# A change to a kernel

A Trainium2 kernel in Tile for eight cores. Each change is traced through the code before it is run; then its result is given, and at the end why.

## The inputs

From the reference program:

~~~python
kernel_name = 'mk_flamingo_gated_d1_seqx_r4_9af99c'
~~~

The reference program's inputs, by name, type and shape, before any split over the cores:

~~~text
x: bfloat16 [8, 256, 256]
ctx_1024: bfloat16 [8, 120, 256]
g_xattn: bfloat16 [1]
g_ffn: bfloat16 [1]
L0_xattn_W: bfloat16 [256, 256]
L0_xattn_b: bfloat16 [256]
L0_ffn_expert_sel: bfloat16 [64, 256]
L0_ffn_keys: bfloat16 [64, 256, 128]
L0_ffn_values: bfloat16 [64, 128, 256]
~~~

## The kernel

This version passes the check below.

~~~python
from concourse import bass, mybir
from concourse.kernels.custom_comms.operand import get_peer_info
from concourse.libnrt import PhysicalAddress
from concourse.replica_groups import logical_to_physical_core_id
BF = mybir.dt.bfloat16
F32 = mybir.dt.float32
I32 = mybir.dt.int32
ALU = mybir.AluOpType
ACT = mybir.ActivationFunctionType
AX = mybir.AxisListType
ENG = mybir.EngineType
E = 64
C = 16
MC = 120
NS = 16
NSB = 64
T = 2
NB = E // 4
EPS = 1e-5
def input_shard_spec():
    return {
        "x": (("core_a", "core_b", "hbm"), None, None),
        "ctx_1024": (("core_a", "core_b", "hbm"), None, None),
    }
def core_address(logical, node):
    return PhysicalAddress.from_phys(logical_to_physical_core_id(logical, node), node_id=node)
def kernel(tc, ins, outs):
    nc = tc.nc
    x_d, ctx_d = ins["x"], ins["ctx_1024"]
    gx_d, gf_d = ins["g_xattn"], ins["g_ffn"]
    W_d, b_d = ins["L0_xattn_W"], ins["L0_xattn_b"]
    sel_d, keys_d, val_d = ins["L0_ffn_expert_sel"], ins["L0_ffn_keys"], ins["L0_ffn_values"]
    out = outs[0]
    V, A, P, G = nc.vector, nc.scalar, nc.tensor, nc.gpsimd
    with tc.sbuf_pool(name="sb", bufs=1) as sb, tc.psum_pool(name="ps", bufs=6) as ps, tc.psum_pool(name="pacc", bufs=1) as pacc, tc.manual_schedule():
        def st(name, shape, dt=F32):
            return sb.tile(shape, dt, name=name)
        def pt(shape, dt=F32):
            return ps.tile(shape, dt, name="w")
        x = st("x", [128, T, 256], BF)
        cx = st("cx", [MC, 384], BF)
        Wt = st("W", [128, 2, 256], BF)
        sel = st("sel", [E, 256], BF)
        bcol = st("bcol", [128, 2], BF)
        g2 = st("g2", [128, 2], BF)
        keys = st("keys", [128, E, 256], BF)
        vals = st("vals", [128, E, 256], BF)
        A.dma_start(out=x[:], in_=x_d[0].rearrange("(t p) d -> p t d", p=128))
        EC = 8
        def load_keys(c):
            es = slice(c * EC, (c + 1) * EC)
            nc.sync.dma_start(out=keys[:, es], in_=keys_d[es].rearrange("e (p two) f -> p e (two f)", two=2))
        def load_vals(c):
            es = slice(c * EC, (c + 1) * EC)
            nc.sync.dma_start(out=vals[:, es], in_=val_d[es].rearrange("e f v -> f e v"))
        nc.sync.dma_start(out=cx[:, :256], in_=ctx_d[0])
        nc.sync.dma_start(out=Wt[:], in_=W_d.rearrange("(k p) q -> p k q", p=128))
        nc.sync.dma_start(out=sel[:], in_=sel_d[:, :])
        with nc.allow_non_contiguous_dma(reason="small"):
            nc.sync.dma_start(out=bcol[:], in_=b_d.rearrange("(k p) -> p k", p=128))
        load_keys(0)
        with nc.allow_non_contiguous_dma(reason="small"):
            nc.sync.dma_start(out=g2[:, 0:1], in_=gx_d.rearrange("(o i) -> o i", o=1).to_broadcast([128, 1]))
            nc.sync.dma_start(out=g2[:, 1:2], in_=gf_d.rearrange("(o i) -> o i", o=1).to_broadcast([128, 1]))
        for c in range(1, E // EC):
            load_keys(c)
        for c in range(E // EC):
            load_vals(c)
        ones = st("ones", [128, 128], BF)
        V.memset(ones[:], 1.0)
        mhalf = st("mhalf", [128, T])
        V.memset(mhalf[:], -0.5)
        warm = st("warm", [128, 1])
        V.memset(warm[:], 0.0)
        A.activation(warm[:], warm[:], ACT.Exp)
        pi = st("pi", [128, 1], I32)
        G.iota(pi[:], pattern=[[0, 1]], base=0, channel_multiplier=1)
        ident = st("ident", [128, 128], BF)
        G.affine_select(out=ident[:], in_=ones[:], compare_op=ALU.is_equal, fill=0.0, base=0, pattern=[[-1, 128]], channel_multiplier=1)
        U = st("U", [128, 128], BF)
        G.affine_select(out=U[:], in_=ones[:], compare_op=ALU.is_ge, fill=0.0, base=0, pattern=[[1, 128]], channel_multiplier=-1)
        ioc = st("ioc", [128, C, E], BF)
        G.iota(ioc[:], pattern=[[1, C], [0, E]], base=1, channel_multiplier=0, allow_small_or_imprecise_dtypes=True)
        pq = st("pq", [128, 2], I32)
        V.tensor_scalar(pq[:, 0:1], pi[:], 15, None, ALU.bitwise_and)
        V.tensor_scalar(pq[:, 1:2], pi[:], 16, None, ALU.bitwise_and)
        pf = st("pf", [128, 2])
        cidx = st("cidx", [128, 2])
        V.tensor_copy(pf[:], pq[:])
        V.tensor_scalar(pf[:, 1:2], pf[:, 1:2], 1.0 / 16.0, None, ALU.mult)
        V.tensor_scalar(pf[:, 0:1], pf[:, 0:1], 301.0, None, ALU.add)
        V.tensor_tensor(cidx[:, 1:2], pf[:, 0:1], pf[:, 1:2], ALU.mult)
        V.tensor_tensor(cidx[:, 0:1], pf[:, 0:1], cidx[:, 1:2], ALU.subtract)
        V.tensor_scalar(cidx[:], cidx[:], -300.0, None, ALU.add)
        hS = st("hS", [128, NS // 4, 640], BF)
        G.memset(hS[:].rearrange("p a b -> p (a b)").bitcast(F32), 0.0)
        wide = ones[:].unsqueeze(1).to_broadcast([128, 4, 128])
        def keep_warm(n):
            pw = pt([128, 4, 128])
            for _ in range(n):
                P.matmul(pw[:], lhsT=ones[:], rhs=wide, start=True, stop=True)
        st1 = st("st1", [128, T, 6])
        mv1 = st("mv1", [128, T, 2])
        r1 = st("r1", [128, T])
        wsum = st("wsum", [128, 2])
        junk = st("junk", [128, 2, 256], BF)
        Wc = st("Wc", [128, 2, 256], BF)
        ctxT = st("ctxT", [128, 2, MC], BF)
        xT = st("xT", [128, 2, T, 128], BF)
        ssum = st("ssum", [E, 1])
        selc = st("selc", [E, 256])
        selh = st("selh", [E, 2, 256], BF)
        keep_warm(4)
        pctx = pt([128, 2, MC], BF)
        for k in range(2):
            P.transpose(pctx[:, k, :], cx[:, k * 128:(k + 1) * 128], ident[:MC, :MC])
        pxT = pt([128, 2, T, 128], BF)
        for t in range(T):
            for k in range(2):
                P.transpose(pxT[:, k, t, :], x[:, t, k * 128:(k + 1) * 128], ident[:])
        A.activation(junk[:, 0, :], Wt[:, 0, :], ACT.Copy, scale=-1.0 / 256.0, accum_out=wsum[:, 0:1])
        V.tensor_reduce(wsum[:, 1:2], Wt[:, 1, :], axis=AX.X, op=ALU.add)
        V.tensor_scalar(wsum[:, 1:2], wsum[:, 1:2], -1.0 / 256.0, None, ALU.mult)
        V.tensor_scalar(Wc[:, 0, :], Wt[:, 0, :], wsum[:, 0:1], None, ALU.add)
        V.tensor_scalar(Wc[:, 1, :], Wt[:, 1, :], wsum[:, 1:2], None, ALU.add)
        A.copy(ctxT[:], pctx[:])
        A.activation(junk[:E, 1, :], sel[:], ACT.Copy, scale=-1.0 / 256.0, accum_out=ssum[:])
        A.copy(xT[:], pxT[:])
        for t in range(T):
            V.bn_stats(st1[:, t, :], x[:, t, :])
        for t in range(T):
            V.bn_aggr(mv1[:, t, :], st1[:, t, :])
        G.tensor_scalar(r1[:], mv1[:, :, 1], EPS, None, ALU.add)
        G.tensor_tensor(r1[:], r1[:], mhalf[:], ALU.pow)
        V.tensor_scalar(selc[:], sel[:], ssum[:], 0.5, ALU.add, ALU.mult)
        pM = pt([128, 2, MC])
        for k in range(2):
            for h in range(2):
                P.matmul(pM[:, k, :], lhsT=Wc[:, h, k * 128:(k + 1) * 128], rhs=ctxT[:, h, :], start=(h == 0), stop=(h == 1))
        pcb = pt([128, MC])
        for h in range(2):
            P.matmul(pcb[:], lhsT=bcol[:, h:h + 1].to_broadcast([128, 128]), rhs=ctxT[:, h, :], start=(h == 0), stop=(h == 1))
        M = st("M", [128, 2, MC], BF)
        A.activation(M[:], pM[:], ACT.Copy, scale=-1.0)
        cb = st("cb", [128, MC])
        A.copy(cb[:], pcb[:])
        V.tensor_copy(selh[:, 0, :], selc[:])
        V.tensor_tensor(selh[:, 1, :], selc[:], selh[:, 0, :], ALU.subtract)
        psc = []
        for t in range(T):
            p_ = pt([128, MC])
            for k in range(2):
                P.matmul(p_[:], lhsT=xT[:, k, t, :], rhs=M[:, k, :], start=(k == 0), stop=(k == 1))
            psc.append(p_)
        pat = [pacc.tile([128, 512], F32, name=f"pat{t}") for t in range(T)]
        for t in range(T):
            P.matmul(pat[t][:, :256], lhsT=ident[:], rhs=x[:, t, :], start=True, stop=False)
        th = st("th", [128, 2])
        A.activation(th[:], g2[:], ACT.Tanh)
        psel = pt([128, 2, 2, E], BF)
        for i in range(2):
            for k in range(2):
                P.transpose(psel[:, k, i, :], selh[:, i, k * 128:(k + 1) * 128], ident[:E, :E])
        selT = st("selT", [128, 2, 2, E], BF)
        A.copy(selT[:], psel[:])
        pcs = pt([MC, E])
        n = 0
        for k in range(2):
            for i in range(2):
                P.matmul(pcs[:], lhsT=ctxT[:, k, :], rhs=selT[:, k, i, :], start=(n == 0), stop=(n == 3))
                n += 1
        nz = st("nz", [128, T, MC])
        nmx = st("nmx", [128, T])
        pe = st("pe", [128, T, MC])
        sume = st("sume", [128, T])
        pn = st("pn", [128, T, MC], BF)
        pTs = st("pTs", [MC, T, 128], BF)
        st2 = st("st2", [128, T, 6])
        mv2 = st("mv2", [128, T, 2])
        r2 = st("r2", [128, T])
        nb2 = st("nb2", [128, T])
        t8 = st("t8", [128, T, 8])
        mask = st("mask", [128, T, E], BF)
        gate = st("gate", [128, T, E], BF)
        posm = st("posm", [128, T, E], BF)
        xg = st("xg", [128, T, 256], BF)
        S = st("S", [128, T, C, E], BF)
        xs = st("xs", [128, 2, E, T, C], BF)
        x2 = st("x2", [128, T, 256])
        for t in range(T):
            V.scalar_tensor_tensor(nz[:, t, :], psc[t][:], r1[:, t:t + 1], cb[:], ALU.mult, ALU.subtract)
            V.tensor_reduce(nmx[:, t:t + 1], nz[:, t, :], axis=AX.X, op=ALU.min)
            A.activation(pe[:, t, :], nz[:, t, :], ACT.Exp, bias=nmx[:, t:t + 1], scale=-1.0, accum_out=sume[:, t:t + 1])
        for t in range(T):
            for k in range(2):
                for i in range(2):
                    P.matmul(pat[t][:, 256:320], lhsT=xT[:, k, t, :], rhs=selT[:, k, i, :], start=False, stop=False)
        V.reciprocal(sume[:, 0:1], sume[:, 0:1])
        V.tensor_scalar(pn[:, 0, :], pe[:, 0, :], sume[:, 0:1], th[:, 0:1], ALU.mult, ALU.mult)
        V.tensor_copy(cx[:, 256:320], pcs[:])
        V.reciprocal(sume[:, 1:2], sume[:, 1:2])
        V.tensor_scalar(pn[:, 1, :], pe[:, 1, :], sume[:, 1:2], th[:, 0:1], ALU.mult, ALU.mult)
        V.tensor_tensor(cx[:, 320:384], pcs[:], cx[:, 256:320], ALU.subtract)
        for t in range(T):
            p_ = pt([MC, 128], BF)
            P.transpose(p_[:], pn[:, t, :], ident[:])
            A.copy(pTs[:, t], p_[:])
        for t in range(T):
            P.matmul(pat[t][:, :320], lhsT=pTs[:, t, :], rhs=cx[:, :320], start=False, stop=False)
            P.matmul(pat[t][:, 256:320], lhsT=pTs[:, t, :], rhs=cx[:, 320:384], start=False, stop=True)
        rep = st("rep", [128, E, T, C], BF)
        G.tensor_copy(rep[:], ident[:].rearrange("p (t e) -> p e t", t=T).unsqueeze(3).to_broadcast([128, E, T, C]))
        ibl = st("ibl", [128, T, NSB])
        ibl1 = st("ibl1", [128, T, NSB])
        for t in range(T):
            for u in range(T):
                G.iota(ibl[u * E:(u + 1) * E, t], pattern=[[1, NSB]], base=0 if t == u else -1000, channel_multiplier=0, allow_small_or_imprecise_dtypes=True)
        G.tensor_scalar(ibl1[:], ibl[:], 1.0, None, ALU.add)
        Ls = st("Ls", [128, 128], BF)
        G.affine_select(out=Ls[:].rearrange("p (a e) -> p a e", a=2), in_=ones[:].rearrange("p (a e) -> p a e", a=2), compare_op=ALU.is_gt, fill=0.0, base=0, pattern=[[0, 2], [1, E]], channel_multiplier=-1)
        kk = st("kk", [128, 7])
        G.iota(kk[:], pattern=[[16, 7]], base=16, channel_multiplier=0, allow_small_or_imprecise_dtypes=True)
        ones7 = st("ones7", [128, 7])
        G.memset(ones7[:], 1.0)
        neg16 = st("neg16", [128, 128], BF)
        G.memset(neg16[:], -16.0)
        ecb = st("ecb", [128, 1], BF)
        G.iota(ecb[:], pattern=[[0, 1]], base=0, channel_multiplier=1, allow_small_or_imprecise_dtypes=True)
        mdup = st("mdup", [128, T, 2, E], BF)
        ppos = [None, None]
        def top4(t):
            V.tensor_scalar(mask[:, t, :], pat[t][:, 256:320], t8[:, t, 3:4], None, ALU.is_ge)
            ppos[t] = pt([128, E])
            P.matmul(ppos[t][:], lhsT=U[:], rhs=mask[:, t, :], start=True, stop=True)
        def rstd(t):
            V.bn_aggr(mv2[:, t, :], st2[:, t, :])
            G.tensor_scalar(r2[:, t:t + 1], mv2[:, t, 1:2], EPS, None, ALU.add)
            G.tensor_tensor(r2[:, t:t + 1], r2[:, t:t + 1], mhalf[:, 0:1], ALU.pow)
        H = C // 2
        def slot_eq(t, c0, n):
            V.tensor_tensor(S[:, t, c0:c0 + n], ioc[:, c0:c0 + n], posm[:, t, :].unsqueeze(1).to_broadcast([128, n, E]), ALU.is_equal)
        def slot_gate(t, c0, n):
            V.tensor_tensor(S[:, t, c0:c0 + n], S[:, t, c0:c0 + n], gate[:, t, :].unsqueeze(1).to_broadcast([128, n, E]), ALU.mult)
        def normed(t):
            if t == 0:
                V.scalar_tensor_tensor(nb2[:, t:t + 1], mv2[:, t, 0:1], -1.0, r2[:, t:t + 1], ALU.mult, ALU.mult)
            A.activation(gate[:, t, :], pat[t][:, 256:320], ACT.Tanh, scale=r2[:, t:t + 1])
            A.activation(xg[:, t, :], pat[t][:, :256], ACT.Identity, bias=nb2[:, t:t + 1], scale=r2[:, t:t + 1])
            V.tensor_scalar(gate[:, t, :], gate[:, t, :], 0.5, 0.5, ALU.mult, ALU.add)
        keep_warm(2)
        V.max(t8[:, 0, :], pat[0][:, 256:320])
        V.bn_stats(st2[:, 0, :], pat[0][:, :256])
        top4(0)
        keep_warm(2)
        rstd(0)
        V.max(t8[:, 1, :], pat[1][:, 256:320])
        V.bn_stats(st2[:, 1, :], pat[1][:, :256])
        top4(1)
        keep_warm(3)
        rstd(1)
        G.tensor_copy(mdup[:], mask[:].unsqueeze(2).to_broadcast([128, T, 2, E]))
        V.tensor_tensor(posm[:, 0, :], ppos[0][:], mask[:, 0, :], ALU.mult)
        slot_eq(0, 0, H)
        normed(0)
        slot_gate(0, 0, H)
        V.tensor_tensor(posm[:, 1, :], ppos[1][:], mask[:, 1, :], ALU.mult)
        V.scalar_tensor_tensor(nb2[:, 1:2], mv2[:, 1, 0:1], -1.0, r2[:, 1:2], ALU.mult, ALU.mult)
        slot_eq(0, H, H)
        slot_gate(0, H, H)
        normed(1)
        slot_eq(1, 0, H)
        slot_gate(1, 0, H)
        slot_eq(1, H, H)
        slot_gate(1, H, H)
        def gather(t, cc, k):
            pg = pt([128, 8, E])
            P.matmul(pg[:], lhsT=xg[:, t, k::2], rhs=S[:, t, cc * 8:(cc + 1) * 8, :], start=True, stop=True)
            dst = xs[:, k, :, t, cc * 8:(cc + 1) * 8].rearrange("p e c -> p c e")
            (A.copy if (t, cc, k) in ((0, 0, 0), (0, 0, 1), (0, 1, 0), (1, 0, 0), (1, 1, 0)) else V.tensor_copy)(dst, pg[:])
        cm = st("cm", [128, 1])
        nbt = st("nbt", [128, 7])
        nb = st("nb", [128, 1])
        nbb = st("nbb", [128, 1], BF)
        sbs = st("sbs", [128, 2])
        Ge = st("Ge", [128, T, NSB], BF)
        Sel = st("Sel", [128, T, NSB], BF)
        Vm = st("Vm", [128, T, NSB], BF)
        ids = st("ids", [1, NSB + 1], I32)
        pgT = st("pgT", [128, 2, 128], BF)
        posT, gateT = pgT[:, 0], pgT[:, 1]
        gather(0, 0, 0)
        gather(0, 0, 1)
        pcnt = pt([128, T])
        for t in range(T):
            P.matmul(pcnt[:, t:t + 1], lhsT=mdup[:, t].rearrange("p a e -> p (a e)"), rhs=ones[:, 0:1], start=True, stop=True)
        V.tensor_reduce(cm[:], pcnt[:], axis=AX.X, op=ALU.max)
        gather(0, 1, 0)
        gather(0, 1, 1)
        V.scalar_tensor_tensor(nbt[:], kk[:], cm[:], ones7[:], ALU.is_lt, ALU.mult, accum_out=nb[:])
        ptr = pt([128, 2, 128], BF)
        P.transpose(ptr[:, 0], posm[:].rearrange("p t e -> p (t e)"), ident[:])
        P.transpose(ptr[:, 1], gate[:].rearrange("p t e -> p (t e)"), ident[:])
        A.copy(pgT[:], ptr[:])
        gather(1, 0, 0)
        gather(1, 0, 1)
        V.tensor_copy(nbb[:], nb[:])
        gather(1, 1, 0)
        gather(1, 1, 1)
        def spill_starts():
            psb = pt([128, 2])
            P.matmul(psb[:, 0:1], lhsT=Ls[:E, :], rhs=nbb[:E, :], start=True, stop=True)
            P.matmul(psb[:1, 1:2], lhsT=ones[:E, 0:1], rhs=nbb[:E, :], start=True, stop=True)
            A.copy(sbs[:, 0:1], psb[:, 0:1])
            A.activation(sbs[:, 1:2], psb[:, 0:1], ACT.Identity, bias=nb[:])
            A.copy(ids[:, NSB:], psb[:1, 1:2])
            V.tensor_scalar(Ge[:], ibl[:], sbs[:, 0:1], None, ALU.is_ge)
            V.scalar_tensor_tensor(Sel[:], ibl[:], sbs[:, 1:2], Ge[:], ALU.is_lt, ALU.mult)
            V.scalar_tensor_tensor(Vm[:], ibl1[:], sbs[:, 0:1], Sel[:], ALU.subtract, ALU.mult)
        def spill_experts():
            pid_ = pt([1, NSB])
            P.matmul(pid_[:], lhsT=ecb[:E, :], rhs=Sel[:E, 0, :], start=True, stop=True)
            A.copy(ids[:, :NSB], pid_[:])
        repS = st("repS", [T * NS, NS, T, C], BF)
        G.tensor_copy(repS[:], ident[:T * NS, :T * NS].rearrange("p (t e) -> p e t", t=T).unsqueeze(3).to_broadcast([T * NS, NS, T, C]))
        every = st("every", [128, 8, T, 256], BF)
        pR = st("pR", [128, NB, 128], BF)
        SmT = st("SmT", [128, T, NB, 128], BF)
        def rep_rows(q):
            pst = pt([128, 4, 128])
            for j in range(4):
                b = q * 4 + j
                P.matmul(pst[:, j, :], lhsT=rep[:, b * 4:(b + 1) * 4].rearrange("p e t c -> p (e t c)"), rhs=posT, start=True, stop=True)
            (A.copy if q < 2 else V.tensor_copy)(pR[:, q * 4:(q + 1) * 4, :], pst[:])
            for t in range(T):
                V.tensor_scalar(SmT[:, t, q * 4:(q + 1) * 4, :], pR[:, q * 4:(q + 1) * 4, :], cidx[:, t:t + 1], None, ALU.is_equal)
        pbS = st("pbS", [128, 2, T, NS], BF)
        Ss = st("Ss", [128, T, C, NS], BF)
        xsS = st("xsS", [128, 2, NS, T, C], BF)
        posbT = st("posbT", [T * NS, 128], BF)
        pRS = st("pRS", [128, 4, 128], BF)
        SmS = st("SmS", [128, T, 4, 128], BF)
        YS = st("YS", [128, 4, 256], BF)
        def spill_positions(b0):
            bs = slice(b0, b0 + NS)
            ppb = pt([128, 2, T, NS])
            P.matmul(ppb[:, 0], lhsT=posT, rhs=Sel[:, :, bs], start=True, stop=False)
            P.matmul(ppb[:, 0], lhsT=neg16[:], rhs=Vm[:, :, bs], start=False, stop=True)
            P.matmul(ppb[:, 1], lhsT=gateT, rhs=Sel[:, :, bs], start=True, stop=True)
            return ppb[:]
        def spill_masks(ppb):
            A.copy(pbS[:], ppb)
            for t in range(T):
                V.tensor_tensor(Ss[:, t], ioc[:, :, :NS], pbS[:, 0, t].unsqueeze(1).to_broadcast([128, C, NS]), ALU.is_equal)
            for t in range(T):
                V.tensor_tensor(Ss[:, t], Ss[:, t], pbS[:, 1, t].unsqueeze(1).to_broadcast([128, C, NS]), ALU.mult)
        def spill_gather():
            for t in range(T):
                pg = pt([128, 2, C, NS])
                for k in range(2):
                    P.matmul(pg[:, k], lhsT=xg[:, t, k::2], rhs=Ss[:, t], start=True, stop=True)
                (A.copy if t == 0 else V.tensor_copy)(xsS[:, :, :, t, :].rearrange("p k b c -> p k c b"), pg[:])
        def spill_pos_t():
            ppt = pt([T * NS, 128], BF)
            P.transpose(ppt[:], pbS[:, 0].rearrange("p t b -> p (t b)"), ident[:])
            A.copy(posbT[:], ppt[:])
        def spill_onehots():
            pst = pt([128, 4, 128])
            for j in range(4):
                P.matmul(pst[:, j, :], lhsT=repS[:, j * 4:(j + 1) * 4].rearrange("p e t c -> p (e t c)"), rhs=posbT[:], start=True, stop=True)
            A.copy(pRS[:], pst[:])
            for t in range(T):
                V.tensor_scalar(SmS[:, t], pRS[:], cidx[:, t:t + 1], None, ALU.is_equal)
        def spill_ids(b0):
            _, eids = nc.values_load_multi_w_load_instructions(ids[0:1, b0:b0 + NS], engines=[ENG.PE], min_val=0, max_val=E - 1, skip_runtime_bounds_check_because="the ids are a 0/1 column selection of 0..63")
            return eids
        def spill_up(eids):
            ph = pt([128, NS, 32])
            for b in range(NS):
                for k in range(2):
                    P.matmul(ph[:, b, :], lhsT=keys[:, bass.ds(eids[b], 1), k * 128:(k + 1) * 128].rearrange("p o f -> p (o f)"), rhs=xsS[:, k, b].rearrange("p t c -> p (t c)"), start=(k == 0), stop=(k == 1))
                    if b < NS - 1 or k == 0:
                        yield
            A.activation(hS[:].rearrange("p g (j q) -> p g j q", q=160)[:, :, :, :32], ph[:].rearrange("p (g j) c -> p g j c", j=4), ACT.Relu)
            yield
            yield
        def spill_down(eids):
            for bb in range(2):
                py = pt([128, 2, 256])
                for i in range(2):
                    for j in range(4):
                        b = (bb * 2 + i) * 4 + j
                        P.matmul(py[:, i, :], lhsT=hS[:, bb * 2 + i, j * 128:(j + 1) * 128], rhs=vals[:, bass.ds(eids[b], 1), :].rearrange("p o f -> p (o f)"), start=(j == 0), stop=(j == 3))
                V.tensor_scalar(YS[:, 2 * bb], py[:, 0], th[:, 1:2], None, ALU.mult)
                A.activation(YS[:, 2 * bb + 1], py[:, 1], ACT.Copy, scale=th[:, 1:2])
        def spill_combine(stop, ts=(0, 1)):
            for j in range(4):
                for t in ts:
                    P.matmul(pat[t][:, :256], lhsT=SmS[:, t, j, :], rhs=YS[:, j, :], start=False, stop=stop and j == 3)
        hT = st("hT", [128, E * 32], BF)
        Y = st("Y", [128, NB, 256], BF)
        def up(q):
            ph = pt([128, 16, 32])
            for j in range(16):
                e = q * 16 + j
                for k in range(2):
                    P.matmul(ph[:, j, :], lhsT=keys[:, e, k * 128:(k + 1) * 128], rhs=xs[:, k, e].rearrange("p t c -> p (t c)"), start=(k == 0), stop=(k == 1))
            h = hT[:, q * 512:(q + 1) * 512]
            A.activation(h, ph[:].rearrange("p a b -> p (a b)"), ACT.Relu)
        def down(b0):
            py = pt([128, 2, 256])
            for i in range(2):
                for j in range(4):
                    e = (b0 + i) * 4 + j
                    P.matmul(py[32 * j:32 * (j + 1), i, :], lhsT=hT[:, e * 32:(e + 1) * 32], rhs=vals[:, e, :], start=True, stop=True)
            if b0 == NB - 2:
                A.activation(Y[:, b0, :], py[:, 0], ACT.Copy, scale=th[:, 1:2])
                V.tensor_scalar(Y[:, b0 + 1, :], py[:, 1], th[:, 1:2], None, ALU.mult)
            elif b0 % 4 == 0:
                A.activation(Y[:, b0:b0 + 2, :], py[:], ACT.Copy, scale=th[:, 1:2])
            else:
                V.tensor_scalar(Y[:, b0:b0 + 2, :], py[:], th[:, 1:2], None, ALU.mult)
        def combine(b0, ts=(0, 1)):
            for b in (b0, b0 + 1):
                for t in ts:
                    P.matmul(pat[t][:, :256], lhsT=SmT[:, t, b, :], rhs=Y[:, b, :], start=(b == 0), stop=False)
        rep_rows(0)
        rep_rows(1)
        spill_starts()
        up(0)
        rep_rows(2)
        up(1)
        rep_rows(3)
        spill_experts()
        ppb = spill_positions(0)
        up(2)
        spill_masks(ppb)
        down(0)
        up(3)
        for t in range(T):
            A.copy(x2[:, t, :], pat[t][:, :256])
        spill_pos_t()
        down(2)
        spill_gather()
        G.memset(every[:].rearrange("p a b c -> p (a b c)").bitcast(F32), 0.0)
        cnt = nc.values_load(ids[0:1, NSB:NSB + 1], engines=[ENG.PE, ENG.Activation, ENG.DVE], min_val=0, max_val=NSB, skip_runtime_bounds_check_because="a count of at most 64 blocks")
        eids = spill_ids(0)
        sp = spill_up(eids)
        def some_up(n):
            for _ in range(n):
                next(sp, None)
        down(4)
        spill_onehots()
        for b0 in (0, 2):
            combine(b0)
            some_up(6)
        down(6)
        some_up(4)
        down(8)
        for b0 in (4, 6):
            combine(b0)
            some_up(8)
        down(10)
        some_up(4)
        down(12)
        for b0 in (8, 10):
            combine(b0)
        down(14)
        spill_down(eids)
        for t in range(T):
            combine(NB - 4, (t,))
            combine(NB - 2, (t,))
            spill_combine(True, (t,))
        with tc.If(cnt > NS, preferred_fallthrough_block=False):
            for b0 in range(NS, NSB, NS):
                spill_masks(spill_positions(b0))
                spill_gather()
                eids = spill_ids(b0)
                for _ in spill_up(eids):
                    pass
                spill_pos_t()
                spill_onehots()
                spill_down(eids)
                for t in range(T):
                    pc = pt([128, 256])
                    for j in range(4):
                        P.matmul(pc[:], lhsT=SmS[:, t, j, :], rhs=YS[:, j, :], start=(j == 0), stop=(j == 3))
                    V.tensor_tensor(x2[:, t, :], pc[:], x2[:, t, :], ALU.add)
        ob = st("ob", [128, T, 256], BF)
        for t in range(T):
            V.tensor_tensor(ob[:, t, :], pat[t][:, :256], x2[:, t, :], ALU.add)
        with tc.collective(replica_groups=[list(range(8))], shared_outs=[every[:]], sems=T) as cc:
            for arm in tc.SwitchCoreId([ENG.Pool]):
                rank = arm.logical % 8
                base = arm.logical - rank
                home = core_address(base, arm.node_id_4)
                if rank:
                    peer = get_peer_info(arm.pa, home)
                    for t in range(T):
                        cc.remote_dma(every[:, rank, t, :], ob[:, t, :], remote_sem=cc.sems[t], pid=peer.peer_pid, routing_id=peer.peer_routing_id, dma_engine_mask=peer.peer_dma_mask)
                else:
                    cc.wait_entry_barrier(synchronizes=[every[:]])
                    n = sum(bin(get_peer_info(core_address(base + r, arm.node_id_4), home).peer_dma_mask).count("1") for r in range(1, 8))
                    for t in range(T):
                        cc.wait_inc(cc.sems[t], n, acquire=[every[:, 1:, t, :]])
        ov = out.rearrange("r (t p) v -> p r t v", p=128)
        for t in range(T):
            A.dma_start(out=ov[:, 0, t, :], in_=ob[:, t, :])
        for t in range(T):
            nc.sync.dma_start(out=ov[:, 1:, t, :], in_=every[:, 1:, t, :])
~~~

## The check

Each version is built for the chip and then run in the instruction-level simulator with its race detector on. The run must end, and the outputs must be finite and agree with the reference within bounds. A version can fail by a data race, a semaphore race, a deadlock, NaN or inf, wrong values, a read of memory that it has not written, or a refusal by the build. The simulator fills memory that was never written with NaN and refuses most reads of bytes that still belong to an earlier tile. Tile gives a tile its slot at its first write; tiles of one tag take their slots in the order in which the code first writes them, while other ready work may be reordered; a deadlock over slots is found when the kernel is built.

## Change 1, to the kernel above

~~~diff
--- before.py
+++ after.py
@@ -53,8 +53,8 @@
         def load_vals(c):
             es = slice(c * EC, (c + 1) * EC)
             nc.sync.dma_start(out=vals[:, es], in_=val_d[es].rearrange("e f v -> f e v"))
+        nc.sync.dma_start(out=Wt[:], in_=W_d.rearrange("(k p) q -> p k q", p=128))
         nc.sync.dma_start(out=cx[:, :256], in_=ctx_d[0])
-        nc.sync.dma_start(out=Wt[:], in_=W_d.rearrange("(k p) q -> p k q", p=128))
         nc.sync.dma_start(out=sel[:], in_=sel_d[:, :])
         with nc.allow_non_contiguous_dma(reason="small"):
             nc.sync.dma_start(out=bcol[:], in_=b_d.rearrange("(k p) -> p k", p=128))
@@ -262,15 +262,15 @@
         V.tensor_tensor(posm[:, 0, :], ppos[0][:], mask[:, 0, :], ALU.mult)
         slot_eq(0, 0, H)
         normed(0)
+        V.tensor_tensor(posm[:, 1, :], ppos[1][:], mask[:, 1, :], ALU.mult)
         slot_gate(0, 0, H)
-        V.tensor_tensor(posm[:, 1, :], ppos[1][:], mask[:, 1, :], ALU.mult)
         V.scalar_tensor_tensor(nb2[:, 1:2], mv2[:, 1, 0:1], -1.0, r2[:, 1:2], ALU.mult, ALU.mult)
+        G.tensor_tensor(S[:, 1, H:], ioc[:, H:], posm[:, 1, :].unsqueeze(1).to_broadcast([128, C - H, E]), ALU.is_equal)
         slot_eq(0, H, H)
+        slot_eq(1, 0, H)
         slot_gate(0, H, H)
         normed(1)
-        slot_eq(1, 0, H)
         slot_gate(1, 0, H)
-        slot_eq(1, H, H)
         slot_gate(1, H, H)
         def gather(t, cc, k):
             pg = pt([128, 8, E])
@@ -384,14 +384,15 @@
             yield
             yield
         def spill_down(eids):
-            for bb in range(2):
-                py = pt([128, 2, 256])
-                for i in range(2):
-                    for j in range(4):
-                        b = (bb * 2 + i) * 4 + j
-                        P.matmul(py[:, i, :], lhsT=hS[:, bb * 2 + i, j * 128:(j + 1) * 128], rhs=vals[:, bass.ds(eids[b], 1), :].rearrange("p o f -> p (o f)"), start=(j == 0), stop=(j == 3))
-                V.tensor_scalar(YS[:, 2 * bb], py[:, 0], th[:, 1:2], None, ALU.mult)
-                A.activation(YS[:, 2 * bb + 1], py[:, 1], ACT.Copy, scale=th[:, 1:2])
+            for g in range(NS // 4):
+                py = pt([128, 256])
+                for j in range(4):
+                    b = g * 4 + j
+                    P.matmul(py[:], lhsT=hS[:, g, j * 128:(j + 1) * 128], rhs=vals[:, bass.ds(eids[b], 1), :].rearrange("p o f -> p (o f)"), start=(j == 0), stop=(j == 3))
+                if g % 2:
+                    A.activation(YS[:, g], py[:], ACT.Copy, scale=th[:, 1:2])
+                else:
+                    V.tensor_scalar(YS[:, g], py[:], th[:, 1:2], None, ALU.mult)
         def spill_combine(stop, ts=(0, 1)):
             for j in range(4):
                 for t in ts:
@@ -407,15 +408,20 @@
             h = hT[:, q * 512:(q + 1) * 512]
             A.activation(h, ph[:].rearrange("p a b -> p (a b)"), ACT.Relu)
         def down(b0):
+            last = b0 == NB - 2
             py = pt([128, 2, 256])
             for i in range(2):
+                po = pt([128, 256])[:] if last else py[:, i, :]
                 for j in range(4):
                     e = (b0 + i) * 4 + j
-                    P.matmul(py[32 * j:32 * (j + 1), i, :], lhsT=hT[:, e * 32:(e + 1) * 32], rhs=vals[:, e, :], start=True, stop=True)
-            if b0 == NB - 2:
-                A.activation(Y[:, b0, :], py[:, 0], ACT.Copy, scale=th[:, 1:2])
-                V.tensor_scalar(Y[:, b0 + 1, :], py[:, 1], th[:, 1:2], None, ALU.mult)
-            elif b0 % 4 == 0:
+                    P.matmul(po[32 * j:32 * (j + 1), :], lhsT=hT[:, e * 32:(e + 1) * 32], rhs=vals[:, e, :], start=True, stop=True)
+                if last and i == 0:
+                    A.activation(Y[:, b0, :], po, ACT.Copy, scale=th[:, 1:2])
+                elif last:
+                    V.tensor_scalar(Y[:, b0 + 1, :], po, th[:, 1:2], None, ALU.mult)
+            if last:
+                return
+            if b0 % 4 == 0:
                 A.activation(Y[:, b0:b0 + 2, :], py[:], ACT.Copy, scale=th[:, 1:2])
             else:
                 V.tensor_scalar(Y[:, b0:b0 + 2, :], py[:], th[:, 1:2], None, ALU.mult)
@@ -423,9 +429,9 @@
             for b in (b0, b0 + 1):
                 for t in ts:
                     P.matmul(pat[t][:, :256], lhsT=SmT[:, t, b, :], rhs=Y[:, b, :], start=(b == 0), stop=False)
+        spill_starts()
         rep_rows(0)
         rep_rows(1)
-        spill_starts()
         up(0)
         rep_rows(2)
         up(1)
@@ -466,9 +472,9 @@
             combine(b0)
         down(14)
         spill_down(eids)
-        for t in range(T):
-            combine(NB - 4, (t,))
-            combine(NB - 2, (t,))
+        combine(NB - 4)
+        combine(NB - 2)
+        for t in range(T):
             spill_combine(True, (t,))
         with tc.If(cnt > NS, preferred_fallthrough_block=False):
             for b0 in range(NS, NSB, NS):
~~~

### Trace

1. The hunks, in order.
   - Loads: the `Wt` and `cx` loads on `nc.sync` swap places.
   - Slots: `posm[:, 1, :]` moves above `slot_gate(0, 0, H)`. `slot_eq(1, H, H)` becomes a `G.tensor_tensor` into `S[:, 1, H:]`. `slot_eq(1, 0, H)` moves above `slot_gate(0, H, H)` and `normed(1)`.
   - `spill_down`: two `[128, 2, 256]` PSUM tiles become four `[128, 256]` tiles of tag "w".
   - `down`: for `b0 == 14`, each half gets its own `[128, 256]` tile of tag "w".
   - `spill_starts()` moves above `rep_rows(0)`.
   - The last combines run over both t, then `spill_combine` runs per t.

2. Loads. Does any consumer depend on queue order? `Wt` is read by `A.activation(junk[:, 0, :], Wt[:, 0, :] ...)` and `cx[:, :256]` by the first transposes. Each consumer waits on its own tile's DMA through Tile's generated semaphores. Destinations are disjoint. The later writes to `cx[:, 256:384]` touch other columns. Only arrival time moves.

3. Early `posm[:, 1, :]`. It reads `ppos[1][:]` and `mask[:, 1, :]`, both produced in `top4(1)`, which stands before `rstd(1)`. The producer matmul needs `U` and `mask` only, so Vector cannot wait on something queued behind itself. The following `slot_gate(0, 0, H)` needs `gate[:, 0, :]`, written by `normed(0)` just above. `ppos[1]` releases its slot slightly earlier.

4. Is the new GpSimd instruction legal? Shapes with C=16, H=8: output `S[:, 1, 8:]` is [128, 8, 64]; `ioc[:, 8:]` is [128, 8, 64]; `posm[:, 1, :]` is [128, 64], unsqueezed and broadcast to [128, 8, 64] with a step of 0. All three are SBUF tiles in bf16, so the rule that GpSimd cannot touch PSUM is not met. The partition dimension is dim 0 over 128 rows. The Trainium skill lists tensor_tensor as a GpSimd operation, slower than on Vector; it does not list the permitted comparison ops. The same engine already runs `ALU.pow` in tensor_tensor and `ALU.is_equal` inside affine_select. Values are 0..128 against 9..16, exact in bf16, so the comparison gives the same 0 or 1.

5. Does anything leave that GpSimd access unordered? Its inputs: `ioc` was written by GpSimd long before, and `posm[:, 1, :]` by Vector three lines above; the latter is a tracked cross-engine dependency. The read of `ioc` after its write on the same engine is tracked by Tile as well, and the broadcast reads only along the free dimension. Its output is next touched by Vector's `slot_gate(1, H, H)`, which reads and writes `S[:, 1, 8:16]` and so waits. The gathers read `S` after that. The neighbour before it on GpSimd is the `mdup` copy, which waits for `mask`; the neighbour after it is the `hS`-independent `G.tensor_copy(repS...)`. Neither waits on `slot_gate(1, H, H)`. The two engines may contend for the shared port pair; that costs time and changes no bytes.

6. Every part of `S` must be compared before it is gated. The new order on Vector is: eq(0,0..7), normed(0), gate(0,0..7), eq(0,8..15), eq(1,0..7), gate(0,8..15), normed(1), gate(1,0..7), gate(1,8..15). For t=1, columns 0..7 have their eq above, columns 8..15 come from GpSimd, and `gate[:, 1, :]` is complete after `normed(1)`. `nb2[:, 1:2]` is still written before `normed(1)` reads it. All 32 slot planes are covered once.

7. `spill_down`, g=0: `py` takes a slot, matmuls j=0..3 read `hS[:, 0, 0:128]` up to `hS[:, 0, 384:512]` with eids 0..3, start at j=0 and stop at j=3; `g % 2` is 0, so Vector writes `YS[:, 0]`. g=1: eids 4..7, ScalarE writes `YS[:, 1]`. g=3: eids 12..15, ScalarE writes `YS[:, 3]`. The old index (bb*2+i)*4+j runs over the same 0..15. Each group now has its own bank, so a `first_mm` no longer shares a bank with a neighbouring group, and the reader of group g does not meet the writes of group g+1. `YS` is filled in all four rows before `spill_combine`.

8. `down(14)`. `last` is true; `py` is created and never written or read. Does it hold a slot? A slot is given at the first write, so it takes none. For i=0, `po` is a new tile's AP; j=0..3 writes rows 0:32 through 96:128 with e=56..59. Each matmul clears bits only in its own quadrant, and the whole 128×256 block is written before `A.activation(Y[:, 14, :], po, ...)`. For i=1, e=60..63, and Vector writes `Y[:, 15, :]`. The `return` skips the general branch. For b0=12, `12 % 4 == 0` goes to ScalarE as before; b0=10 goes to Vector with `po = py[:, i, :]`, whose row slices match the old indexing.

9. Can six "w" slots deadlock? Worst stretch: `spill_up`'s `ph` plus down tiles. The generator yields 31 times in the matmuls, then the Relu is issued, then two yields. The `some_up` calls total 6+6+4+8+8+4 = 36, and the 32nd `next` issues the Relu, before the last `some_up(4)` and before `down(12)`. From `down(14)` on, six short tiles are first written: two, then four. Each has its reader right after it, and that reader waits only on `th` and its own matmuls. `pat` holds two separate banks, giving 6+2 = 8 banks. In the `If` body, `spill_up`'s tile is drained before `spill_down` begins. No cycle forms.

10. `spill_starts` earlier. It reads `Ls`, `nbb`, `ones`, `nb`, `ibl`, `ibl1`; `nbb` is written by `V.tensor_copy(nbb[:], nb[:])` between the gathers above. It writes `sbs`, `ids[:, NSB:]`, `Ge`, `Sel`, `Vm`. On ScalarE its copies precede those of `rep_rows`; on Vector, `Ge` waits on `sbs`, which waits on `psb`, whose matmuls stand on the PE ahead of `rep_rows(0)`. The PE needs `Ls`, `ones` and `nbb` there. `Sel` still precedes `spill_experts` and `spill_positions`.

11. Final accumulation. `combine(12)` and `combine(14)` use start only for b==0, so all are adds; then `spill_combine(True, (0,))` stops bank `pat0` at j=3 and `(1,)` stops `pat1`. Contributions per t are 16 blocks of `Y` plus 4 of `YS`, as before, with the same order inside each t. The two t live in different banks, so interleaving them affects no bits. The `ob` add reads `pat[t]` after these matmuls by dependency, and the `x2` copies were taken before `combine(0)`.

12. Forecast: no fault was found. The riskiest new access is the GpSimd write of `S[:, 1, H:]`, closed by `slot_gate(1, H, H)` being its dependent consumer and by SBUF-only bf16 operands. The small remaining doubts are the comparison op on GpSimd at build and the untouched `py` tile; the printed lines give neither a failure. The version is expected to pass.

Verdict before the run: it passes the check (chance of passing: 86 in 100).

### Result

The version was refused by the build.

~~~text
AssertionError: tensor_tensor on nc.gpsimd: is_equal with in0 dt.bfloat16, in1 dt.bfloat16 and out dt.bfloat16 has no Pool-engine datapath: with a floating-point out the Pool engine runs only pow, or add, subtract and mult on floating-point inputs (neuron-cc: NCC_IBIR766 "the Pool engine only supports pow/add/subtract/mult for float TensorTensor", or NCC_IXCG966 / NCC_IXCG083 when in0 is a 32- or 64-bit integer); use nc.vector.tensor_tensor
~~~

## Trying a fix

The message refuses one `tensor_tensor` on `nc.gpsimd`: op `is_equal`, with in0, in1 and out all bfloat16. With a floating-point out, the Pool engine runs only pow, or add, subtract and mult on floating-point inputs. The line is the change's `G.tensor_tensor(S[:, 1, H:], ioc[:, H:], ...)`: `ioc`, `posm` and `S` are all BF tiles. Step 4 inferred legality from `pow` and from `is_equal` inside `affine_select`; neither provides a Pool tensor_tensor comparison. The other two `G.tensor_tensor` lines use `pow` and stand. A repair must compare columns 8 to 15 of t=1 on an engine that has the op, before `slot_gate(1, H, H)`. `slot_eq(1, H, H)` does this on Vector; placed on the refused line, it follows the Vector write of `posm[:, 1, :]` and leaves the remaining reorder intact.

~~~diff
--- before.py
+++ after.py
@@ -266,5 +266,5 @@
         slot_gate(0, 0, H)
         V.scalar_tensor_tensor(nb2[:, 1:2], mv2[:, 1, 0:1], -1.0, r2[:, 1:2], ALU.mult, ALU.mult)
-        G.tensor_tensor(S[:, 1, H:], ioc[:, H:], posm[:, 1, :].unsqueeze(1).to_broadcast([128, C - H, E]), ALU.is_equal)
+        slot_eq(1, H, H)
         slot_eq(0, H, H)
         slot_eq(1, 0, H)
~~~

The comparison becomes the Vector form that the passing kernel used, with the same operands and bytes. All four halves of `S` are compared once and gated afterwards, and no new tile or slot appears. The remaining risk is a fault hidden by the early refusal: the never-written `py` in `down(14)`, or the four short "w" tiles of `spill_down`. Their readers follow directly, within six slots, so a pass is likely. Chance of passing: 88 in 100.

The patched version passed the check.

The run confirms that the refused comparison was the only fault the check finds here, and that the new PSUM tiles and `py` in `down(14)` pass with it; no hunk was tested alone, and the patched version was not run on a chip. The patch cures the fault and gives up the move of this comparison to GpSimd. After `normed(1)`, before `slot_gate(1, H, H)`, was another place for it.

## Why change 1 failed

The build's assertion decides the case: on GpSimd a tensor_tensor is legal only for an allowed pairing of op and dtypes, whatever its shapes, memory, values or order. Before the change every tensor_tensor comparison, `slot_eq` and the one in `spill_masks`, was issued on `V`, which has the op; that choice of engine protected these lines.

On a chip. The build refuses this version, so no program exists and nothing reaches a chip.

The trace in hindsight. Step 4 went wrong. It leaned on "The same engine already runs `ALU.pow` in tensor_tensor and `ALU.is_equal` inside affine_select", as if an op accepted by one instruction were accepted by another. In the kernel before the change, the `G.tensor_tensor` calls use `ALU.pow` on F32 tiles, and `is_equal` on GpSimd stands only as a `compare_op`. Exactness of the values, also argued there, says nothing of legality. Step 12 named the doubt about the op but set it aside because "the printed lines give neither a failure", although they give the op no support either; the SBUF-only bf16 operands that it cites do not settle whether the op exists.

Step 12's other doubt, the untouched `py` tile, came to nothing: the patched version keeps it and passed. Step 5 names the neighbours on GpSimd correctly, the `mdup` copy before and the `repS` copy after. Step 9's count holds as well: 31 matmul yields, then the Relu at the 32nd of 36 calls, which ends the second `some_up(8)`, before `down(10)` and so before `down(12)`.

To carry over. When an elementwise instruction is moved from Vector to GpSimd, check its exact op together with the dtypes of both inputs and the output: as the message puts it, a tensor_tensor there with a floating-point output runs only pow, or add, subtract and mult on floating-point inputs, and an op seen inside `affine_select` proves nothing for tensor_tensor.
